# Raw-tile refills moved to the Pool queue, and the x transpose of the third batch in each group moved from TensorE to VectorE

A Trainium2 kernel in raw Bass, reviewed for correctness before it was run.

## The reference

~~~python
import numpy as np
import jax
import jax.numpy as jnp
def _softmax(x, axis=-1):
    return jax.nn.softmax(x, axis=axis)
def _gelu(x):
    return jax.nn.gelu(x, approximate=True)
def _silu(x):
    return jax.nn.silu(x)
def _sigmoid(x):
    return jax.nn.sigmoid(x)
def _layernorm(x, axis=-1, eps=1e-05):
    m = jnp.mean(x, axis=axis, keepdims=True)
    v = jnp.var(x, axis=axis, keepdims=True)
    return (x - m) / jnp.sqrt(v + eps)
def _scatter_add(tgt, idx, src, axis=0):
    return tgt.at[idx].add(src)
def _segment_sum(src, seg, n):
    return jax.ops.segment_sum(src, seg, n)
kernel_name = 'mk_xattn_seq_d2_seqx_r4_68b0c5'
def setup_inputs(seed: int=0):
    np.random.seed(seed)
    _w = jnp.asarray
    def _rec_inputs():
        import jax
        import jax.numpy as jnp
        _rk = jax.random.key(seed)
        x = -0.000125 + 0.9999 * jax.random.normal(jax.random.fold_in(_rk, 1), (32, 128, 1024), jnp.float32)
        _lenS = 128 - jax.random.randint(jax.random.fold_in(_rk, 7), (32,), 0, max(1, 128 // 4) + 1, jnp.int32)
        _lenS2 = 128 - jax.random.randint(jax.random.fold_in(_rk, 8), (32,), 0, max(1, 128 // 4) + 1, jnp.int32)
        _ctx_4096P = jax.random.normal(jax.random.fold_in(_rk, 11), (32, 16, 1024), jnp.float32)
        _ctx_4096c = jax.random.dirichlet(jax.random.fold_in(_rk, 511), 0.3 * jnp.ones((16,), jnp.float32), (32, 128))
        _ctx_4096t = jnp.einsum('bsk,bkd->bsd', _ctx_4096c, _ctx_4096P)
        _ctx_4096t = _ctx_4096t * jax.lax.rsqrt(jnp.mean(jnp.square(_ctx_4096t)) + 1e-12) * 0.953939
        ctx_4096 = -1.52775e-05 + 0.999936 * (_ctx_4096t + 0.3 * jax.random.normal(jax.random.fold_in(_rk, 611), (32, 128, 1024), jnp.float32))
        return (x, ctx_4096)
    x, ctx_4096 = _rec_inputs()
    def _L0_xattn_setup():
        import jax, jax.numpy as jnp
        import numpy as np
        B, C, N, H = (16, 128, 1024, 8)
        key = jax.random.key(seed)
        ks = jax.random.split(key, 10)
        s = 0.02
        return {'rgb_emb': jax.random.normal(ks[0], (B, C, N), jnp.float32), 'geo_emb': jax.random.normal(ks[1], (B, C, N), jnp.float32), 'wq_rgb': jax.random.normal(ks[2], (C, C), jnp.float32) * s, 'wk_rgb': jax.random.normal(ks[3], (C, C), jnp.float32) * s, 'wv_rgb': jax.random.normal(ks[4], (C, C), jnp.float32) * s, 'wq_point': jax.random.normal(ks[5], (C, C), jnp.float32) * s, 'wk_point': jax.random.normal(ks[6], (C, C), jnp.float32) * s, 'wv_point': jax.random.normal(ks[7], (C, C), jnp.float32) * s, 'proj_r2p': jax.random.normal(ks[8], (C, C), jnp.float32) * s, 'proj_p2r': jax.random.normal(ks[9], (C, C), jnp.float32) * s}
    _L0_xattn_all = _L0_xattn_setup()
    _L0_xattn_in = {k: v for k, v in _L0_xattn_all.items() if k in ('wq_rgb', 'wk_rgb', 'wv_rgb', 'wq_point', 'wk_point', 'wv_point', 'proj_r2p', 'proj_p2r')}
    del _L0_xattn_all
    def _L1_xattn_setup():
        import jax, jax.numpy as jnp
        import numpy as np
        NUM_HEADS = 8
        EPS = 1e-05
        def _conv1x1(W, b, t):
            return jnp.einsum('oc,bcl->bol', W, t) + b[None, :, None]
        key = jax.random.key(seed)
        ks = jax.random.split(key, 12)
        B, C, E, L = (16, 128, 128, 1024)
        s = lambda k, shape, sc=1.0: jax.random.normal(k, shape, dtype=jnp.float32) * sc
        return {'x': s(ks[0], (B, E, L)), 'y': s(ks[1], (B, C, L)), 'Wq': s(ks[2], (E, C), 0.02), 'bq': jnp.zeros((E,), jnp.float32), 'Wk': s(ks[3], (E, C), 0.02), 'bk': jnp.zeros((E,), jnp.float32), 'Wv': s(ks[4], (E, E), 0.02), 'bv': jnp.zeros((E,), jnp.float32), 'Wo': s(ks[5], (E, E), 0.02), 'bo': jnp.zeros((E,), jnp.float32), 'gn_w': jnp.ones((E,), jnp.float32), 'gn_b': jnp.zeros((E,), jnp.float32)}
    _L1_xattn_all = _L1_xattn_setup()
    _L1_xattn_in = {k: v for k, v in _L1_xattn_all.items() if k in ('Wq', 'bq', 'Wk', 'bk', 'Wv', 'bv', 'Wo', 'bo', 'gn_w', 'gn_b')}
    del _L1_xattn_all
    return {'x': x, 'ctx_4096': ctx_4096, 'L0_xattn_wq_rgb': _L0_xattn_in['wq_rgb'], 'L0_xattn_wk_rgb': _L0_xattn_in['wk_rgb'], 'L0_xattn_wv_rgb': _L0_xattn_in['wv_rgb'], 'L0_xattn_wq_point': _L0_xattn_in['wq_point'], 'L0_xattn_wk_point': _L0_xattn_in['wk_point'], 'L0_xattn_wv_point': _L0_xattn_in['wv_point'], 'L0_xattn_proj_r2p': _L0_xattn_in['proj_r2p'], 'L0_xattn_proj_p2r': _L0_xattn_in['proj_p2r'], 'L1_xattn_Wq': _L1_xattn_in['Wq'], 'L1_xattn_bq': _L1_xattn_in['bq'], 'L1_xattn_Wk': _L1_xattn_in['Wk'], 'L1_xattn_bk': _L1_xattn_in['bk'], 'L1_xattn_Wv': _L1_xattn_in['Wv'], 'L1_xattn_bv': _L1_xattn_in['bv'], 'L1_xattn_Wo': _L1_xattn_in['Wo'], 'L1_xattn_bo': _L1_xattn_in['bo'], 'L1_xattn_gn_w': _L1_xattn_in['gn_w'], 'L1_xattn_gn_b': _L1_xattn_in['gn_b']}
def reference(x, ctx_4096, L0_xattn_wq_rgb, L0_xattn_wk_rgb, L0_xattn_wv_rgb, L0_xattn_wq_point, L0_xattn_wk_point, L0_xattn_wv_point, L0_xattn_proj_r2p, L0_xattn_proj_p2r, L1_xattn_Wq, L1_xattn_bq, L1_xattn_Wk, L1_xattn_bk, L1_xattn_Wv, L1_xattn_bv, L1_xattn_Wo, L1_xattn_bo, L1_xattn_gn_w, L1_xattn_gn_b):
    import jax
    import jax.numpy as jnp
    def _L0_xattn_ref(rgb_emb, geo_emb, wq_rgb, wk_rgb, wv_rgb, wq_point, wk_point, wv_point, proj_r2p, proj_p2r):
        import jax, jax.numpy as jnp
        import numpy as np
        B, C, N, H = (16, 128, 1024, 8)
        rgb = jnp.transpose(rgb_emb, (0, 2, 1))
        geo = jnp.transpose(geo_emb, (0, 2, 1))
        b, n, c = rgb.shape
        d = c // H
        scale = d ** (-0.5)
        def heads(x, w):
            return (x @ w.T).reshape(b, n, H, d).transpose(0, 2, 1, 3)
        def xca(q, k, v):
            attn = jax.nn.softmax(jnp.einsum('bhni,bhnj->bhij', q, k) * scale, axis=-1)
            out = jnp.einsum('bhnd,bhde->bhne', v, attn)
            return out.transpose(0, 2, 1, 3).reshape(b, n, c)
        res_p2r = xca(heads(rgb, wq_rgb), heads(geo, wk_point), heads(geo, wv_point)) @ proj_p2r.T
        res_r2p = xca(heads(geo, wq_point), heads(rgb, wk_rgb), heads(rgb, wv_rgb)) @ proj_r2p.T
        rgb_att = jnp.transpose(rgb + res_p2r, (0, 2, 1))
        geo_att = jnp.transpose(geo + res_r2p, (0, 2, 1))
        return rgb_att + geo_att
    def _L1_xattn_ref(x, y, Wq, bq, Wk, bk, Wv, bv, Wo, bo, gn_w, gn_b):
        import jax, jax.numpy as jnp
        import numpy as np
        NUM_HEADS = 8
        EPS = 1e-05
        def _conv1x1(W, b, t):
            return jnp.einsum('oc,bcl->bol', W, t) + b[None, :, None]
        B, E, Lx = x.shape
        H = NUM_HEADS
        Dh = E // H
        q = _conv1x1(Wq, bq, y).reshape(B, H, Dh, -1)
        k = _conv1x1(Wk, bk, y).reshape(B, H, Dh, -1)
        v = _conv1x1(Wv, bv, x).reshape(B, H, Dh, Lx)
        scores = jnp.einsum('bhdl,bhel->bhde', q, k) / jnp.sqrt(jnp.float32(E))
        attn = jax.nn.softmax(scores, axis=-1)
        out = jnp.einsum('bhde,bhel->bhdl', attn, v).reshape(B, E, Lx)
        o = _conv1x1(Wo, bo, out) + x
        mu = jnp.mean(o, axis=(1, 2), keepdims=True)
        var = jnp.var(o, axis=(1, 2), keepdims=True)
        o_hat = (o - mu) * jax.lax.rsqrt(var + EPS)
        return o_hat * gn_w[None, :, None] + gn_b[None, :, None]
    x = _L0_xattn_ref(x, ctx_4096, L0_xattn_wq_rgb, L0_xattn_wk_rgb, L0_xattn_wv_rgb, L0_xattn_wq_point, L0_xattn_wk_point, L0_xattn_wv_point, L0_xattn_proj_r2p, L0_xattn_proj_p2r)
    x = _L1_xattn_ref(x, ctx_4096, L1_xattn_Wq, L1_xattn_bq, L1_xattn_Wk, L1_xattn_bk, L1_xattn_Wv, L1_xattn_bv, L1_xattn_Wo, L1_xattn_bo, L1_xattn_gn_w, L1_xattn_gn_b)
    return x
_drawn_inputs = setup_inputs
def setup_inputs(seed=0):
    import zlib
    import numpy as np
    out = dict(_drawn_inputs(seed))
    spreads = {'L1_xattn_bq': (0.0, 0.622),
     'L1_xattn_bk': (0.0, 0.62),
     'L1_xattn_bv': (0.0, 0.8),
     'L1_xattn_bo': (0.0, 0.1),
     'L1_xattn_gn_w': (1.0, 0.2),
     'L1_xattn_gn_b': (0.0, 0.1)}
    factors = {'L0_xattn_wq_rgb': 8.0,
     'L0_xattn_wk_rgb': 8.0,
     'L0_xattn_wv_rgb': 5.76,
     'L0_xattn_wq_point': 8.0,
     'L0_xattn_wk_point': 8.0,
     'L0_xattn_wv_point': 6.109,
     'L0_xattn_proj_r2p': 5.615,
     'L0_xattn_proj_p2r': 5.841,
     'L1_xattn_Wq': 3.15,
     'L1_xattn_Wk': 2.889}
    for name, (base, spread) in spreads.items():
        noise = np.random.default_rng([zlib.crc32(name.encode()), seed]).standard_normal(out[name].shape)
        drawn = base * np.exp(spread * noise) if base else spread * noise
        out[name] = jnp.asarray(drawn.astype(out[name].dtype))
    for name, factor in factors.items():
        out[name] = (out[name] * factor).astype(out[name].dtype)
    return out
~~~

## The kernel before

This version passed the check below.

Parts that the change does not touch are left out, as marked.

~~~python
import concourse.bass as bass
from concourse import mybir
from concourse.alu_op_type import AluOpType as ALU
from contextlib import ExitStack
B, C, N, H = 32, 128, 1024, 8
EPS = 1e-5
PAIRS = B // 2
CH = N // C
HC = CH // 2
HALF = N // 2
QUADS = 4
H64 = C // 2
W32 = 32
XC = C + 1
GW = XC + C
TB = 4
PIECES = 4
WARM = 2
NEG = -1e30
WNAMES = ["kpT", "qpT", "kT", "qrT", "krT", "qT", "vp", "vr", "oT", "ppT", "prT", "v", "bk_rows", "bq_rows"]
VNAMES = ["bq", "bo", "gn_w", "gn_b"]
def cross_attention_pair_kernel(nc, x, y, weights, vectors, quad_rows, consts, out):
    f32, f32r = mybir.dt.float32, mybir.dt.float32r
    ACT = mybir.ActivationFunctionType
    AX = mybir.AxisListType
    ctx = ExitStack()
    with ctx:
        def sb(name, shape, dt=f32):
            return ctx.enter_context(nc.sbuf_tensor(name, shape, dt))
        def pb(name, shape):
            return ctx.enter_context(nc.psum_tensor(name, shape, f32))
        def sem(name):
            return ctx.enter_context(nc.semaphore(name))
# ... lines 34 to 45 left out
        def w(name):
            return wt[:, WNAMES.index(name), :]
        def col(name):
            k = VNAMES.index(name)
            return vec[:, k:k + 1]
        nbq = sb("nbq", [C, 1])
        mask6 = sb("mask6", [C, 6, W32])
        raw = [sb(f"raw{n}", [C, 2, N]) for n in range(4)]
        y_blocks = [sb(f"y_blocks{n}", [C, QUADS, N // QUADS]) for n in range(4)]
        x_blocks = [sb(f"x_blocks{n}", [C, QUADS, N // QUADS]) for n in range(2)]
        xy_hi = [sb(f"xy_hi{n}", [C, 2, N], f32r) for n in range(4)]
        xy_lo = [sb(f"xy_lo{n}", [C, 2, N], f32r) for n in range(4)]
        t = [sb(f"t{n}", [C, CH, GW]) for n in range(TB)]
        gram = sb("gram", [C, 2, GW])
        u12 = sb("u12", [C, 2, 2, C])
        u3 = sb("u3", [C, 2, C])
        sk = sb("sk", [C, 2, C])
        smax = sb("smax", [C, 6])
        ssum = sb("ssum", [C, 6])
# ... lines 65 to 87 left out
        res = [sb(f"res{n}", [C, N]) for n in range(4)]
        tpx = [pb(f"tpx{n}", [C, HC, C]) for n in range(2)]
        gacc = pb("gacc", [C, HALF])
        mid = pb("mid", [C, 2, HALF])
# ... lines 92 to 94 left out
        pstat = stat[:, 8:12].rearrange("p (b m) -> p b m", m=2)
        gacc_b = [gacc[:, 0:GW], stat[:, H64:H64 + GW]]
        oacc = [pb(f"oacc{n}", [C, HALF]) for n in range(2)]
        tail = [tpx[i].rearrange("p m r -> p (m r)") for i in range(2)]
        u12_bank, u3_bank = (mid0, tail[0]), (mid1, tail[1])
        sc = [bank[:, k:k + 6 * W32].rearrange("p (i c) -> p i c", c=W32) for bank, k in ((mid0, 0), (tail[1], 2 * C))]
        probs = [bank[:, k:k + 6 * W32].rearrange("p (i c) -> p i c", c=W32) for bank, k in ((mid0, 6 * W32), (tail[0], 0))]
        abv_s = [bank[:, 12 * W32:12 * W32 + 2] for bank in (mid0, tail[0])]
        o_next = [oacc, [gacc, oacc[0]]]
        o_last = [tail, [oacc[1], gacc]]
        y_early = [oacc, [mid0, mid1], oacc, oacc]
        consts_in = sem("consts_in")
        weights_in = sem("weights_in")
        x_in = [sem(f"x_in{n}") for n in range(4)]
        y_in = [sem(f"y_in{n}") for n in range(4)]
        blocks_in = [sem(f"blocks_in{n}") for n in range(4)]
        x_blocks_in = [sem(f"x_blocks_in{n}") for n in range(2)]
        x_half_in = [sem(f"x_half_in{n}") for n in range(2)]
        y_half_in = [sem(f"y_half_in{n}") for n in range(2)]
        stored = [sem(f"stored{n}") for n in range(4)]
        prepared = sem("prepared")
        attn_zero = sem("attn_zero")
        warm_set = sem("warm_set")
        ones_set = sem("ones_set")
        x_transposed = [sem(f"x_transposed{n}") for n in range(2)]
        y_early_done = sem("y_early_done")
        xt_ready = [sem(f"xt_ready{n}") for n in range(2)]
        yt_ready = sem("yt_ready")
        gram_done = sem("gram_done")
# ... lines 124 to 171 left out
        final_norm_ready = sem("final_norm_ready")
        def steps(eng, step):
            step(0, 0, True, False, False, False)
            step(0, 1, True, True, False, False)
            step(1, 0, True, True, True, False)
            step(1, 1, True, True, True, True)
            with eng.Fori(2, PAIRS // 2) as i:
                step(i, 0, True, True, True, True)
                step(i, 1, True, True, True, True)
            step(PAIRS // 2, 0, False, True, True, True)
            step(PAIRS // 2, 1, False, False, True, True)
        def before(h, u):
            return (h - 1, 0) if u == 1 else (h - 2, 1)
        BOTH = slice(0, 2)
        QUAD_ORDER = (0, 2, 1, 3)
        block = ctx.enter_context(nc.Block())
        @block.sync
        def _(sp):
            def load_x(h, n):
                sp.dma_start(raw[n][:, 0, :], x[4 * h + n]).then_inc(x_in[n], 16)
            def load_y(h, n):
                sp.dma_start(raw[n][:, 1, :], y[4 * h + n]).then_inc(y_in[n], 16)
            def load_blocks(h, n):
                blocks = y[4 * h + n].rearrange("(i c) (a m) -> a c i m", c=W32, a=QUADS)
                for a in QUAD_ORDER:
                    sp.dma_start(y_blocks[n][W32 * a:W32 * (a + 1), :, :], blocks[a]).then_inc(blocks_in[n], 16)
            def load_x_blocks(h, u):
                blocks = x[4 * h + 2 * u + 1].rearrange("(i c) (a m) -> a c i m", c=W32, a=QUADS)
                for a in QUAD_ORDER:
                    sp.dma_start(x_blocks[u][W32 * a:W32 * (a + 1), :, :], blocks[a]).then_inc(x_blocks_in[u], 16)
            sp.dma_start(cst[:, :], consts).then_inc(consts_in, 16)
            for i in range(2):
                cols = slice(HALF * i, HALF * (i + 1))
                sp.dma_start(raw[0][:, 0, cols], x[0][:, cols]).then_inc(x_half_in[i], 16)
                sp.dma_start(raw[0][:, 1, cols], y[0][:, cols]).then_inc(y_half_in[i], 16)
            load_x(0, 1)
            load_y(0, 1)
            sp.dma_start(vec[:, :], vectors).then_inc(weights_in, 16)
            sp.dma_start(quad[:, :, :], quad_rows).then_inc(weights_in, 16)
            sp.dma_start(wt[:, :, :], weights).then_inc(weights_in, 16)
            k = WNAMES.index("prT")
            sp.dma_start(w_rot[0:H64, :, :], weights[H64:C, k:k + 2, :]).then_inc(weights_in, 16)
            sp.dma_start(w_rot[H64:C, :, :], weights[0:H64, k:k + 2, :]).then_inc(weights_in, 16)
            for n in range(2, 4):
                load_x(0, n)
                load_y(0, n)
            load_blocks(1, 0)
            load_blocks(1, 1)
            load_x_blocks(1, 0)
            def raw_free(h, u, b):
                n = 4 * h + 2 * u + b
                sp.wait_ge(split_hi, 2 * n + 2)
                sp.wait_ge(split_lo, 2 * n + 2)
                if isinstance(n, int) and n < 4:
                    sp.wait_ge(y_early_done, 2 * n + 2)
                    sp.wait_ge(x_transposed[b], n - b + 2)
                elif b == 0:
                    sp.wait_ge(x_transposed[0], n + 2)
            def refill_raw(h, u, b):
                raw_free(h, u, b)
                load_x(h + 1, 2 * u + b)
                load_y(h + 1, 2 * u + b)
            def refill_blocks(h, u, b):
                n = 4 * h + 2 * u + b
                sp.wait_ge(yt_ready, 2 * n + 2)
                load_blocks(h + 1, 2 * u + b)
                if b == 1:
                    sp.wait_ge(xt_ready[1], n + 1)
                    load_x_blocks(h + 1, u)
            def store(h, u, b):
                q = 4 * h + 2 * u + b - 4
                sp.wait_ge(normed, q + 3)
                if q == B - 3:
                    sp.wait_ge(half_normed, 1)
                if q == B - 1:
                    sp.wait_ge(last_normed, 1)
                sp.dma_start(out[q], res[2 * u + b][:, :]).then_inc(stored[2 * u + b], 16)
            def step(h, u):
                refill_blocks(h, u, 0)
                refill_raw(h - 1 + u, 1 - u, 1)
                refill_blocks(h, u, 1)
                refill_raw(h, u, 0)
            refill_raw(0, 0, 0)
            load_blocks(1, 2)
            refill_raw(0, 0, 1)
            load_blocks(1, 3)
            load_x_blocks(1, 1)
            refill_raw(0, 1, 0)
            with sp.Fori(1, PAIRS // 2 - 1) as i:
                step(i, 0)
                step(i, 1)
            last = PAIRS // 2 - 1
            refill_raw(last - 1, 1, 1)
            store(last + 1, 0, 0)
            store(last + 1, 0, 1)
            store(last + 1, 1, 0)
            store(last + 1, 1, 1)
            for n in range(4):
                sp.wait_ge(stored[n], 16 * (B // 4 + 1))
        @block.tensor
        def _(pe):
            def warm_up():
# ... lines 274 to 276 left out
                for k in range(count):
                    pe.matmul(gacc[:, 0:C], warm[:, 0:C], warm[:, C:2 * C], start=True, stop=True)
            pe.wait_ge(warm_set, 1)
            warm_up()
            pe.wait_ge(consts_in, 16)
            pe.wait_ge(ones_set, TB)
            def x_transpose(h, u, i):
                p = 2 * h + u
                if i == 0:
                    pe.wait_ge(x_in[2 * u], 16 * (h + 1))
                if isinstance(p, int) and p == 2:
                    pe.wait_ge(xt_ready[1], 3 + i)
                pe.wait_ge(xt_ready[0], 2 * p - 1 + i)
                chunks = raw[2 * u][:, 0, :].rearrange("c (r m) -> c m r", m=CH)
                for c in range(HC):
                    mm = pe.transpose(tpx[i][:, c, :], chunks[:, HC * i + c], ident)
                mm.then_inc(x_transposed[0], 1)
            def x_transpose_early(n, i):
                if n == 0:
                    pe.wait_ge(x_half_in[i], 16)
                elif i == 0:
                    pe.wait_ge(x_in[n], 16)
                if n > 0:
                    pe.wait_ge(xt_ready[(n - 1) % 2], 2 * ((n - 1) // 2) + 1 + i)
                for c in range(HC):
                    cols = slice((HC * i + c) * C, (HC * i + c + 1) * C)
                    mm = pe.transpose(tpx[i][:, c, :], raw[n][:, 0, cols], ident)
                mm.then_inc(x_transposed[n % 2], 1)
            def y_transpose_early(n, i):
                if n == 0:
                    pe.wait_ge(y_half_in[i], 16)
                elif i == 0:
                    pe.wait_ge(y_in[n], 16)
                if n > 1:
                    pe.wait_ge(yt_ready, (1, 5)[n - 2] + i)
                bank = y_early[n][i][:, :].rearrange("p (c r) -> p c r", r=C)
                for c in range(HC):
                    cols = slice((HC * i + c) * C, (HC * i + c + 1) * C)
                    mm = pe.transpose(bank[:, c, :], raw[n][:, 1, cols], ident)
                mm.then_inc(y_early_done, 1)
            def gram_chunks(h, u, b, begin, end):
                slot = 2 * u + b
                n = 4 * h + slot
                tb, acc = t[slot], gacc_b[b]
                if begin % HC == 0:
                    pe.wait_ge(xt_ready[b], 2 * (2 * h + u) + begin // HC + 1)
                    pe.wait_ge(yt_ready, 2 * n + begin // HC + 1)
                if begin == 0 and not (isinstance(n, int) and n < 2):
                    pe.wait_ge(gram_ready, n - 1)
# ... lines 326 to 336 left out
            def gram_full_width(h, u, b, begin, end):
                n = 4 * h + 2 * u + b
                if begin % HC == 0:
                    pe.wait_ge(xt_ready[b], 2 * (2 * h + u) + begin // HC + 1)
                    pe.wait_ge(yt_ready, 2 * n + begin // HC + 1)
                if begin == 0 and n >= 2:
                    pe.wait_ge(gram_ready, n - 1)
# ... lines 344 to 347 left out
            def out_half(h, u, b, half, parts=range(2), banks=(oacc, oacc), bank_free=None):
# ... lines 349 to 352 left out
                if 0 in parts:
                    if half == 0:
                        if b == 0:
                            pe.wait_ge(pqhi_ready, 2 * h + u + 1)
                        pe.wait_ge(split_hi, 2 * n + 2)
                        pe.wait_ge(split_lo, 2 * n + 2)
                    if bank_free is None:
                        pe.wait_ge(o_out, 2 * n + 1 + half)
# ... lines 361 to 377 left out
            def u12_products(p, last=False):
# ... lines 379 to 382 left out
                if last:
                    pe.wait_ge(xt_ready[0], 2 * PAIRS)
                elif not (isinstance(p, int) and p < 1):
                    pe.wait_ge(c_ready, p)
# ... lines 387 to 454 left out
            def step(h, u, front, middle, back, post):
                p = 2 * h + u
                if front and not middle:
# ... lines 458 to 468 left out
                    gram_full_width(h, u, 1, 4, 8)
                elif front and not back:
                    x_transpose_early(2, 0)
                    x_transpose_early(2, 1)
# ... lines 473 to 481 left out
                    gram_full_width(h, u, 0, 0, 4)
                    gram_full_width(h, u, 0, 4, 8)
                    gram_full_width(h, u, 1, 0, 4)
                    z_operands(p - 1)
                    gram_full_width(h, u, 1, 4, 5)
                    z_products(p - 1)
                    gram_full_width(h, u, 1, 5, 8)
                    m_products(p - 1, False)
                elif front:
                    x_transpose(h, u, 0)
                    pq_products(p - 2)
                    x_transpose(h, u, 1)
                    u12_products(p - 1)
                    out_half(h - 1, u, 0, 0)
                    u3_products(p - 1)
                    if post:
                        group_moments(p - 3)
                    out_half(h - 1, u, 0, 1)
                    scores(p - 1)
                    gram_chunks(h, u, 0, 0, 4)
                    gram_chunks(h, u, 0, 4, 8)
                    if post:
                        pe.wait_ge(var_ready, p - 2)
                    gram_chunks(h, u, 1, 0, 4)
# ... lines 506 to 512 left out
                    out_half(h - 1, u, 1, 1, parts=(1,))
                elif middle:
                    n = 4 * (h - 1) + 2 * u
                    u12_products(p - 1, True)
# ... lines 517 to 531 left out
                    out_half(h - 1, u, 1, 1, parts=(1,), banks=o_next)
                else:
                    n = 4 * (h - 1) + 2 * u
                    out_half(h - 1, u, 0, 0, banks=o_last, bank_free=0)
# ... lines 536 to 540 left out
                    group_moments(p - 2, slice(0, 1))
                    out_half(h - 1, u, 1, 1, parts=(1,), banks=o_last)
                    group_moments(p - 2, slice(1, 2))
            steps(pe, step)
        @block.scalar
        def _(act):
            def xt_out(h, u, b, i):
                slot = 2 * u + b
                n = 4 * h + slot
                act.wait_ge(x_transposed[b], 2 * (2 * h + u) + i + 1)
                if i == 0 and not (isinstance(n, int) and n < TB):
                    act.wait_ge(gram_done, n - TB + 1)
                act.activation(t[slot][:, HC * i:HC * (i + 1), XC:GW], tpx[i][:, :, :], ACT.Copy)\
                    .then_inc(xt_ready[b], 1)
            def keys_times_sums(p):
                if isinstance(p, int) and p < 1:
                    act.wait_ge(weights_in, 80)
                else:
                    act.wait_ge(scores_done, p)
                act.wait_ge(gram_ready, 2 * p + 2)
                for a in range(2):
                    last = act.activation(sk[:, a, :], w("kT"), ACT.Copy, scale=gram[:, a, C:XC])
                last.then_inc(sk_ready, 1)
            def norm_scale(p, bs=BOTH):
# ... lines 565 to 591 left out
            def gram_out(p, b):
                n = 2 * p + b
                act.wait_ge(gram_done, n + 1)
                if b == 0 and not (isinstance(p, int) and p < 1):
                    act.wait_ge(u3_done, p)
                    act.wait_ge(u3_ready, p)
                    act.wait_ge(sk_ready, p)
                act.activation(gram[:, b, 0:GW], gacc_b[b][:, :], ACT.Copy).then_inc(gram_ready, 1)
            def split_high(h, u, b, s, back):
                slot = 2 * u + b
                n = 4 * h + slot
                act.wait_ge((x_in, y_in)[s][slot], 16 * (h + 1))
                if isinstance(n, int) and n == 0:
                    for half in range(2):
                        act.wait_ge((x_half_in, y_half_in)[s][half], 16)
                if s == 0 and back:
                    act.wait_ge(o_done, 2 * n - 6)
                act.activation(xy_hi[slot][:, s, :], raw[slot][:, s, :], ACT.Copy).then_inc(split_hi, 1)
            def out_to_sbuf(h, u, b, half, banks=(oacc, oacc)):
                n = 4 * h + 2 * u + b
                act.wait_ge(o_done, 2 * n + half + 1)
# ... lines 613 to 616 left out
            def normalise_last(h, u, b, halves):
                if b == 0:
                    act.wait_ge(norm_ready, 2 * h + u + 2)
                    scale, shift = nscale[:, 0:1], nbias[:, 0:1]
                else:
                    act.wait_ge(final_norm_ready, 1)
                    scale, shift = final_norm[:, 0:1], final_norm[:, 1:2]
# ... lines 624 to 640 left out
            def step(h, u, front, middle, back, post):
                p = 2 * h + u
                if front and not middle:
                    xt_out(h, u, 0, 0)
                    xt_out(h, u, 0, 1)
                    split_high(h, u, 0, 0, back)
                    xt_out(h, u, 1, 0)
                    split_high(h, u, 0, 1, back)
                    gram_out(p, 0)
                    xt_out(h, u, 1, 1)
                    split_high(h, u, 1, 0, back)
                    split_high(h, u, 1, 1, back)
                    gram_out(p, 1)
                elif front and not back:
                    xt_out(h, u, 0, 0)
                    xt_out(h, u, 0, 1)
                    keys_times_sums(p - 1)
                    u12_out(p - 1)
                    xt_out(h, u, 1, 0)
                    xt_out(h, u, 1, 1)
                    split_high(h, u, 0, 0, back)
                    exponent(p - 1)
                    gram_out(p, 0)
                    split_high(h, u, 0, 1, back)
                    z_out(p - 1)
                    gram_out(p, 1)
                elif front:
                    xt_out(h, u, 0, 0)
                    pq_high(p - 2, u)
                    xt_out(h, u, 0, 1)
                    u12_out(p - 1)
                    split_high(h - 1 + u, 1 - u, 1, 0, post)
                    keys_times_sums(p - 1)
                    out_to_sbuf(h - 1, u, 0, 0)
                    split_high(h - 1 + u, 1 - u, 1, 1, post)
                    out_to_sbuf(h - 1, u, 0, 1)
                    if post:
                        norm_scale(p - 3)
                        normalise(*before(h, u), 0)
                    exponent(p - 1)
                    if post:
                        store(*before(h, u), 0)
                        normalise(*before(h, u), 1)
                    split_high(h, u, 0, 0, back)
                    if post:
                        store(*before(h, u), 1)
                    gram_out(p, 0)
                    split_high(h, u, 0, 1, back)
                    gram_out(p, 1)
                    z_out(p - 1)
                    out_to_sbuf(h - 1, u, 1, 0)
                    out_to_sbuf(h - 1, u, 1, 1)
                elif middle:
                    u12_out(p - 1, True)
                    keys_times_sums(p - 1)
# ... lines 696 to 719 left out
        def _(dve):
# ... lines 721 to 724 left out
            for n in range(TB):
                dve.memset(t[n][:, :, C:XC], 1.0).then_inc(ones_set, 1)
            dve.memset(gate[:, 1:2], 0.0).then_inc(o_out, 2)
            dve.memset(gate[:, 2:3], 0.0).then_inc(normed, 2)
            dve.memset(gate[:, 8:9], 0.0).then_inc(x_in[0], 16)
            dve.memset(gate[:, 9:10], 0.0).then_inc(y_in[0], 16)
            dve.memset(gate[:, 7:8], 0.0).then_inc(norm_ready, 1)
            for n in range(4):
                dve.memset(gate[:, 3 + n:4 + n], 0.0).then_inc(stored[n], 16)
            dve.wait_ge(attn_zero, 2 * QUADS)
            def prepare():
                dve.wait_ge(consts_in, 16)
# ... lines 737 to 750 left out
            def y_early_out(n, i):
                dve.wait_ge(y_early_done, 2 * n + i + 1)
                dve.tensor_copy(t[n][:, HC * i:HC * (i + 1), 0:C],
                                y_early[n][i][:, :].rearrange("p (c r) -> p c r", r=C)).then_inc(yt_ready, 1)
            def y_transpose(h, u, b, i):
                slot = 2 * u + b
                n = 4 * h + slot
                if i == 0:
                    dve.wait_ge(blocks_in[slot], 16 * QUADS * h)
                    if not (isinstance(n, int) and n < TB):
                        dve.wait_ge(gram_done, n - TB + 1)
                blocks = y_blocks[slot][:, :, :].rearrange("p i (c m) -> p m i c", c=W32)
                dst = t[slot][:, HC * i:HC * (i + 1), 0:C].rearrange("p m (i c) -> p m i c", c=W32)
                dve.transpose(dst, blocks[:, HC * i:HC * (i + 1)]).then_inc(yt_ready, 1)
            def x_transpose(h, u, i):
                n = 4 * h + 2 * u + 1
                if i == 0:
                    dve.wait_ge(x_blocks_in[u], 16 * QUADS * h)
                    dve.wait_ge(gram_done, n - TB + 1)
                blocks = x_blocks[u][:, :, :].rearrange("p i (c m) -> p m i c", c=W32)
                dst = t[2 * u + 1][:, HC * i:HC * (i + 1), XC:GW].rearrange("p m (i c) -> p m i c", c=W32)
                dve.transpose(dst, blocks[:, HC * i:HC * (i + 1)]).then_inc(xt_ready[1], 1)
            def gram_mirror(p):
                dve.wait_ge(gram_ready, 2 * p + 2)
                for i, j in ((0, 3), (1, 0), (2, 0), (3, 2)):
                    rows, cols = slice(W32 * i, W32 * (i + 1)), slice(W32 * j, W32 * (j + 1))
                    last = dve.transpose(gram[rows, :, cols], gram[cols, :, rows])
                last.then_inc(gram_full, 1)
            def pq_low(p, parity):
                dve.wait_ge(pqhi_ready, p + 1)
                dve.tensor_tensor(pq_lo[parity][:, :, :, :].rearrange("p a s c -> p (a s c)"), mid1[:, :],
                                  pq_hi[parity][:, :, :, :].rearrange("p a s c -> p (a s c)").bitcast(f32),
                                  ALU.subtract).then_inc(pqlo_ready, 1)
            def half_stats(h, u, b, half):
                n = 4 * h + 2 * u + b
                dve.wait_ge(o_out, 2 * n + half + 3)
                dve.bn_stats(hstat[:, b, half, :], res[2 * u + b][:, half * HALF:(half + 1) * HALF])\
                    .then_inc(hstat_ready, 1)
            def half_stats_last(h, u, b, half):
                dve.wait_ge(o_done, 2 * (4 * h + 2 * u + b) + half + 1)
                dve.bn_stats(hstat[:, b, half, :], o_last[b][half][:, :]).then_inc(hstat_ready, 1)
            def half_moments(p, bs=BOTH):
                dve.wait_ge(hstat_ready, 4 * p + 2 * bs.stop)
                dve.memset(gate[:, 0:1], 0.0)
                for b in range(bs.start, bs.stop):
                    dve.bn_aggr(pstat[:, b, :], hstat[:, b, :, :]).then_inc(pstat_ready, 1)
            def partition_moments(p, u, bs=BOTH):
                count = p + 1 + bs.start
                dve.wait_ge(pstat_ready, 2 * p + bs.stop)
# ... lines 800 to 806 left out
                last.then_inc(mom_ready, 1)
            def variance(p, u, bs=BOTH):
                count = p + 1 + bs.start
                dve.wait_ge(stat_done, count)
# ... lines 811 to 835 left out
            def normalise_last(h, u, b, half):
                dve.wait_ge(final_norm_ready, 1)
                dve.wait_ge(stored[2 * u + b], 16 * (h + 1))
                dve.tensor_scalar(res[2 * u + b][:, half * HALF:(half + 1) * HALF], o_last[b][half][:, :],
                                  final_norm[:, 0:1], final_norm[:, 1:2], ALU.mult, ALU.add).then_inc(last_normed, 1)
            def u3_out(p, tail_banks=False):
                dve.wait_ge(u3_done, p + 1)
                for a in range(2):
# ... lines 844 to 846 left out
                last.then_inc(u3_ready, 1)
            def shift_scores(p, last=False):
                bank = sc[last]
                dve.wait_ge(scores_done, p + 1)
# ... lines 851 to 854 left out
                dve.tensor_tensor(bank[:, :, :], bank[:, :, :], smax[:, :].unsqueeze(2).broadcast_to([C, 6, W32]),
                                  ALU.subtract).then_inc(shifted, 1)
            def softmax_out(p, last=False):
                bank = probs[last]
                dve.wait_ge(exp_ready, p + 1)
# ... lines 860 to 874 left out
                dve.tensor_tensor(attn[:, :, :].rearrange("p i (s c) -> p i s c", c=W32),
                                  bank.unsqueeze(2).broadcast_to([C, 6, 2, W32]),
                                  sinv2[:, :, :].unsqueeze(3).broadcast_to([C, 6, 2, W32]), ALU.mult).then_inc(attn_ready, 1)
            def n12_out(p):
                dve.wait_ge(m12_done, p + 1)
                dve.tensor_tensor(nmat[:, 0:2, :, :].rearrange("p i a c -> p (i a) c"),
                                  mid1[:, :].rearrange("p (i c) -> p i c", c=C),
                                  ident.unsqueeze(1).broadcast_to([C, 4, C]), ALU.add)
            def n3_out(p):
                dve.wait_ge(m3_done, p + 1)
                dve.wait_ge(wo_abv_done, p + 1)
                dve.tensor_tensor(nmat[:, 2, :, :], mid0[:, 0:2 * C].rearrange("p (i c) -> p i c", c=C),
                                  ident.unsqueeze(1).broadcast_to([C, 2, C]), ALU.add).then_inc(n_ready, 1)
            def c_out(p, parity):
                dve.wait_ge(wo_abv_done, p + 1)
                dve.tensor_scalar(cshift[parity][:, :], mid0[:, 2 * C:2 * C + 2], col("bo"), None, ALU.add)\
                    .then_inc(c_ready, 1)
            def step(h, u, front, middle, back, post, ahead=True):
                p = 2 * h + u
                if front and not middle:
                    for b in range(2):
                        for i in range(2):
                            y_early_out(b, i)
                    prepare()
                    gram_mirror(p)
                elif front and not back:
                    y_early_out(2, 0)
                    y_early_out(2, 1)
                    u3_out(p - 1)
                    y_early_out(3, 0)
                    y_early_out(3, 1)
                    shift_scores(p - 1)
                    softmax_out(p - 1)
                    y_transpose(h + 1, 0, 0, 0)
                    y_transpose(h + 1, 0, 0, 1)
                    n12_out(p - 1)
                    n3_out(p - 1)
                    c_out(p - 1, 1 - u)
                    gram_mirror(p)
                elif front:
                    if post:
                        half_stats(*before(h, u), 1, 1)
                        half_moments(p - 3)
                        partition_moments(p - 3, 1 - u)
                    pq_low(p - 2, u)
                    y_transpose(h, u, 1, 0)
                    y_transpose(h, u, 1, 1)
                    u3_out(p - 1)
                    if post:
                        variance(p - 3, 1 - u)
                    x_transpose(h, u, 0)
                    shift_scores(p - 1)
                    x_transpose(h, u, 1)
                    softmax_out(p - 1)
                    half_stats(h - 1, u, 0, 0)
                    half_stats(h - 1, u, 0, 1)
                    if ahead:
                        y_transpose(h + u, 1 - u, 0, 0)
                        y_transpose(h + u, 1 - u, 0, 1)
                    gram_mirror(p)
                    half_stats(h - 1, u, 1, 0)
                    n12_out(p - 1)
                    n3_out(p - 1)
                    c_out(p - 1, 1 - u)
                elif middle:
                    half_stats(*before(h, u), 1, 1)
                    u3_out(p - 1, True)
                    half_moments(p - 3)
                    shift_scores(p - 1, True)
                    pq_low(p - 2, u)
                    softmax_out(p - 1, True)
                    partition_moments(p - 3, 1 - u)
                    half_stats(h - 1, u, 0, 0)
                    z_out_last(p - 1)
                    half_stats(h - 1, u, 0, 1)
                    n12_out(p - 1)
                    n3_out(p - 1)
                    variance(p - 3, 1 - u)
                    c_out(p - 1, 1 - u)
                    half_stats(h - 1, u, 1, 0)
                    pq_low(p - 1, 1 - u)
                    half_stats(h - 1, u, 1, 1)
                    half_moments(p - 2)
# ... lines 958 to 972 left out
            last = PAIRS // 2 - 1
            step(0, 0, True, False, False, False)
            step(0, 1, True, True, False, False)
            step(1, 0, True, True, True, False)
            step(1, 1, True, True, True, True)
            with dve.Fori(2, last) as i:
                step(i, 0, True, True, True, True)
                step(i, 1, True, True, True, True)
            step(last, 0, True, True, True, True)
            step(last, 1, True, True, True, True, ahead=False)
            step(last + 1, 0, False, True, True, True)
            step(last + 1, 1, False, False, True, True)
        @block.gpsimd
        def _(pool):
            pool.wait_ge(consts_in, 16)
            def split_low(h, u, b, s):
                slot = 2 * u + b
                pool.wait_ge(split_hi, 2 * (4 * h + slot) + s + 1)
                for c in range(PIECES):
                    cols = slice(c * N // PIECES, (c + 1) * N // PIECES)
                    piece = pool.tensor_tensor(xy_lo[slot][:, s, cols], raw[slot][:, s, cols],
                                               xy_hi[slot][:, s, cols].bitcast(f32), ALU.subtract)
                piece.then_inc(split_lo, 1)
            def deviation(p, bs=BOTH):
                pool.wait_ge(var_ready, p + 1 + bs.start)
                pool.tensor_tensor(rstd[:, bs], var[:, bs], neg_half[:, bs], ALU.pow).then_inc(rstd_ready, 1)
            def normalise_second_half(h, u, b):
                pool.wait_ge(norm_ready, 2 * h + u + 2)
                pool.tensor_scalar(res[2 * u + b][:, HALF:N], res[2 * u + b][:, HALF:N], nscale[:, b:b + 1],
                                   nbias[:, b:b + 1], ALU.mult, ALU.add).then_inc(half_normed, 1)
            def step(h, u, front, middle, back, post):
                p = 2 * h + u
                if middle and back:
                    split_low(h - 1 + u, 1 - u, 1, 0)
                    if front and post:
                        deviation(p - 3)
                    split_low(h - 1 + u, 1 - u, 1, 1)
                if front:
                    split_low(h, u, 0, 0)
                    split_low(h, u, 0, 1)
                    if not middle:
                        split_low(h, u, 1, 0)
                        split_low(h, u, 1, 1)
                elif middle:
                    deviation(p - 3)
                    deviation(p - 2)
                else:
                    deviation(p - 2, slice(0, 1))
                    normalise_second_half(h - 1, 0, 1)
                    deviation(p - 2, slice(1, 2))
            steps(pool, step)
def kernel(**inputs):
    import numpy as np
    import concourse.bacc as _bacc
    from concourse import mybir as _mybir
    from concourse.bass_utils import run_bass_kernel_spmd as _run
    a = {k: np.asarray(v) for k, v in inputs.items()}
    l0 = lambda k: a["L0_xattn_" + k]
    l1 = lambda k: a["L1_xattn_" + k]
    rows = lambda v: np.broadcast_to(v[None, :], (C, C))
# ... lines 1033 to 1038 left out
    quad_rows = np.ascontiguousarray(np.stack(
        [np.repeat(l1(k).reshape(QUADS, W32), W32, axis=0) for k in ("bk", "bv")], axis=1))
    ch = np.arange(C)
    w32 = np.arange(W32)
# ... lines 1043 to 1049 left out
    args = [nc.dram_tensor(f"in_{k}", v.shape, _mybir.dt.from_np(v.dtype), kind="ExternalInput").ap()
            for k, v in arrays.items()]
    out = nc.dram_tensor("out", (B, C, N), _mybir.dt.float32, kind="ExternalOutput").ap()
# ... lines 1053 to 1056 left out
~~~

## The change

The change takes the steady-state reloads of `raw` off the SP queue and issues them from Pool, right after the `split_low` that is the last Pool use of the tile. The reloads get their own semaphores, `x_refilled` and `y_refilled`. It also gives slot 2 its own `x_blocks` tile, so that from the second group on its x is transposed by 32x32 blocks on VectorE, as slots 1 and 3 already are. TensorE and ScalarE then handle only slot 0's x transpose, and VectorE's odd step is reordered to fit the added work.

~~~diff
--- before.py
+++ after.py
@@ -51,9 +51,9 @@
         nbq = sb("nbq", [C, 1])
         mask6 = sb("mask6", [C, 6, W32])
         raw = [sb(f"raw{n}", [C, 2, N]) for n in range(4)]
         y_blocks = [sb(f"y_blocks{n}", [C, QUADS, N // QUADS]) for n in range(4)]
-        x_blocks = [sb(f"x_blocks{n}", [C, QUADS, N // QUADS]) for n in range(2)]
+        x_blocks = {n: sb(f"x_blocks{n}", [C, QUADS, N // QUADS]) for n in (1, 2, 3)}
         xy_hi = [sb(f"xy_hi{n}", [C, 2, N], f32r) for n in range(4)]
         xy_lo = [sb(f"xy_lo{n}", [C, 2, N], f32r) for n in range(4)]
         t = [sb(f"t{n}", [C, CH, GW]) for n in range(TB)]
         gram = sb("gram", [C, 2, GW])
@@ -105,11 +105,13 @@
         y_early = [oacc, [mid0, mid1], oacc, oacc]
         consts_in = sem("consts_in")
         weights_in = sem("weights_in")
         x_in = [sem(f"x_in{n}") for n in range(4)]
+        x_refilled = [sem(f"x_refilled{n}") for n in range(4)]
+        y_refilled = [sem(f"y_refilled{n}") for n in range(4)]
         y_in = [sem(f"y_in{n}") for n in range(4)]
         blocks_in = [sem(f"blocks_in{n}") for n in range(4)]
-        x_blocks_in = [sem(f"x_blocks_in{n}") for n in range(2)]
+        x_blocks_in = {n: sem(f"x_blocks_in{n}") for n in (1, 2, 3)}
         x_half_in = [sem(f"x_half_in{n}") for n in range(2)]
         y_half_in = [sem(f"y_half_in{n}") for n in range(2)]
         stored = [sem(f"stored{n}") for n in range(4)]
         prepared = sem("prepared")
@@ -194,12 +196,12 @@
             def load_blocks(h, n):
                 blocks = y[4 * h + n].rearrange("(i c) (a m) -> a c i m", c=W32, a=QUADS)
                 for a in QUAD_ORDER:
                     sp.dma_start(y_blocks[n][W32 * a:W32 * (a + 1), :, :], blocks[a]).then_inc(blocks_in[n], 16)
-            def load_x_blocks(h, u):
-                blocks = x[4 * h + 2 * u + 1].rearrange("(i c) (a m) -> a c i m", c=W32, a=QUADS)
+            def load_x_blocks(h, n):
+                blocks = x[4 * h + n].rearrange("(i c) (a m) -> a c i m", c=W32, a=QUADS)
                 for a in QUAD_ORDER:
-                    sp.dma_start(x_blocks[u][W32 * a:W32 * (a + 1), :, :], blocks[a]).then_inc(x_blocks_in[u], 16)
+                    sp.dma_start(x_blocks[n][W32 * a:W32 * (a + 1), :, :], blocks[a]).then_inc(x_blocks_in[n], 16)
             sp.dma_start(cst[:, :], consts).then_inc(consts_in, 16)
             for i in range(2):
                 cols = slice(HALF * i, HALF * (i + 1))
                 sp.dma_start(raw[0][:, 0, cols], x[0][:, cols]).then_inc(x_half_in[i], 16)
@@ -216,29 +218,16 @@
                 load_x(0, n)
                 load_y(0, n)
             load_blocks(1, 0)
             load_blocks(1, 1)
-            load_x_blocks(1, 0)
-            def raw_free(h, u, b):
-                n = 4 * h + 2 * u + b
-                sp.wait_ge(split_hi, 2 * n + 2)
-                sp.wait_ge(split_lo, 2 * n + 2)
-                if isinstance(n, int) and n < 4:
-                    sp.wait_ge(y_early_done, 2 * n + 2)
-                    sp.wait_ge(x_transposed[b], n - b + 2)
-                elif b == 0:
-                    sp.wait_ge(x_transposed[0], n + 2)
-            def refill_raw(h, u, b):
-                raw_free(h, u, b)
-                load_x(h + 1, 2 * u + b)
-                load_y(h + 1, 2 * u + b)
+            load_x_blocks(1, 1)
             def refill_blocks(h, u, b):
                 n = 4 * h + 2 * u + b
                 sp.wait_ge(yt_ready, 2 * n + 2)
                 load_blocks(h + 1, 2 * u + b)
                 if b == 1:
                     sp.wait_ge(xt_ready[1], n + 1)
-                    load_x_blocks(h + 1, u)
+                    load_x_blocks(h + 1, 2 * u + 1)
             def store(h, u, b):
                 q = 4 * h + 2 * u + b - 4
                 sp.wait_ge(normed, q + 3)
                 if q == B - 3:
@@ -247,22 +236,20 @@
                     sp.wait_ge(last_normed, 1)
                 sp.dma_start(out[q], res[2 * u + b][:, :]).then_inc(stored[2 * u + b], 16)
             def step(h, u):
                 refill_blocks(h, u, 0)
-                refill_raw(h - 1 + u, 1 - u, 1)
+                if u == 1:
+                    sp.wait_ge(xt_ready[0], 4 * h + 4)
+                    load_x_blocks(h + 1, 2)
                 refill_blocks(h, u, 1)
-                refill_raw(h, u, 0)
-            refill_raw(0, 0, 0)
             load_blocks(1, 2)
-            refill_raw(0, 0, 1)
+            load_x_blocks(1, 2)
             load_blocks(1, 3)
-            load_x_blocks(1, 1)
-            refill_raw(0, 1, 0)
+            load_x_blocks(1, 3)
             with sp.Fori(1, PAIRS // 2 - 1) as i:
                 step(i, 0)
                 step(i, 1)
             last = PAIRS // 2 - 1
-            refill_raw(last - 1, 1, 1)
             store(last + 1, 0, 0)
             store(last + 1, 0, 1)
             store(last + 1, 1, 0)
             store(last + 1, 1, 1)
@@ -282,9 +269,9 @@
             pe.wait_ge(ones_set, TB)
             def x_transpose(h, u, i):
                 p = 2 * h + u
                 if i == 0:
-                    pe.wait_ge(x_in[2 * u], 16 * (h + 1))
+                    pe.wait_ge(x_refilled[2 * u], 16 * h)
                 if isinstance(p, int) and p == 2:
                     pe.wait_ge(xt_ready[1], 3 + i)
                 pe.wait_ge(xt_ready[0], 2 * p - 1 + i)
                 chunks = raw[2 * u][:, 0, :].rearrange("c (r m) -> c m r", m=CH)
@@ -487,11 +474,13 @@
                     z_products(p - 1)
                     gram_full_width(h, u, 1, 5, 8)
                     m_products(p - 1, False)
                 elif front:
-                    x_transpose(h, u, 0)
+                    if u == 0:
+                        x_transpose(h, u, 0)
                     pq_products(p - 2)
-                    x_transpose(h, u, 1)
+                    if u == 0:
+                        x_transpose(h, u, 1)
                     u12_products(p - 1)
                     out_half(h - 1, u, 0, 0)
                     u3_products(p - 1)
                     if post:
@@ -546,9 +535,12 @@
         def _(act):
             def xt_out(h, u, b, i):
                 slot = 2 * u + b
                 n = 4 * h + slot
-                act.wait_ge(x_transposed[b], 2 * (2 * h + u) + i + 1)
+                if isinstance(n, int) and n < 4:
+                    act.wait_ge(x_transposed[b], 2 * u + i + 1)
+                else:
+                    act.wait_ge(x_transposed[0], 2 * h + 3 + i)
                 if i == 0 and not (isinstance(n, int) and n < TB):
                     act.wait_ge(gram_done, n - TB + 1)
                 act.activation(t[slot][:, HC * i:HC * (i + 1), XC:GW], tpx[i][:, :, :], ACT.Copy)\
                     .then_inc(xt_ready[b], 1)
@@ -599,9 +591,12 @@
                 act.activation(gram[:, b, 0:GW], gacc_b[b][:, :], ACT.Copy).then_inc(gram_ready, 1)
             def split_high(h, u, b, s, back):
                 slot = 2 * u + b
                 n = 4 * h + slot
-                act.wait_ge((x_in, y_in)[s][slot], 16 * (h + 1))
+                if isinstance(h, int) and h == 0:
+                    act.wait_ge((x_in, y_in)[s][slot], 16)
+                else:
+                    act.wait_ge((x_refilled, y_refilled)[s][slot], 16 * h)
                 if isinstance(n, int) and n == 0:
                     for half in range(2):
                         act.wait_ge((x_half_in, y_half_in)[s][half], 16)
                 if s == 0 and back:
@@ -664,11 +659,13 @@
                     split_high(h, u, 0, 1, back)
                     z_out(p - 1)
                     gram_out(p, 1)
                 elif front:
-                    xt_out(h, u, 0, 0)
+                    if u == 0:
+                        xt_out(h, u, 0, 0)
                     pq_high(p - 2, u)
-                    xt_out(h, u, 0, 1)
+                    if u == 0:
+                        xt_out(h, u, 0, 1)
                     u12_out(p - 1)
                     split_high(h - 1 + u, 1 - u, 1, 0, post)
                     keys_times_sums(p - 1)
                     out_to_sbuf(h - 1, u, 0, 0)
@@ -761,16 +758,17 @@
                         dve.wait_ge(gram_done, n - TB + 1)
                 blocks = y_blocks[slot][:, :, :].rearrange("p i (c m) -> p m i c", c=W32)
                 dst = t[slot][:, HC * i:HC * (i + 1), 0:C].rearrange("p m (i c) -> p m i c", c=W32)
                 dve.transpose(dst, blocks[:, HC * i:HC * (i + 1)]).then_inc(yt_ready, 1)
-            def x_transpose(h, u, i):
-                n = 4 * h + 2 * u + 1
+            def x_transpose(h, u, b, i):
+                slot = 2 * u + b
+                n = 4 * h + slot
                 if i == 0:
-                    dve.wait_ge(x_blocks_in[u], 16 * QUADS * h)
+                    dve.wait_ge(x_blocks_in[slot], 16 * QUADS * h)
                     dve.wait_ge(gram_done, n - TB + 1)
-                blocks = x_blocks[u][:, :, :].rearrange("p i (c m) -> p m i c", c=W32)
-                dst = t[2 * u + 1][:, HC * i:HC * (i + 1), XC:GW].rearrange("p m (i c) -> p m i c", c=W32)
-                dve.transpose(dst, blocks[:, HC * i:HC * (i + 1)]).then_inc(xt_ready[1], 1)
+                blocks = x_blocks[slot][:, :, :].rearrange("p i (c m) -> p m i c", c=W32)
+                dst = t[slot][:, HC * i:HC * (i + 1), XC:GW].rearrange("p m (i c) -> p m i c", c=W32)
+                dve.transpose(dst, blocks[:, HC * i:HC * (i + 1)]).then_inc(xt_ready[b], 1)
             def gram_mirror(p):
                 dve.wait_ge(gram_ready, 2 * p + 2)
                 for i, j in ((0, 3), (1, 0), (2, 0), (3, 2)):
                     rows, cols = slice(W32 * i, W32 * (i + 1)), slice(W32 * j, W32 * (j + 1))
@@ -910,9 +908,9 @@
                     n12_out(p - 1)
                     n3_out(p - 1)
                     c_out(p - 1, 1 - u)
                     gram_mirror(p)
-                elif front:
+                elif front and u == 0:
                     if post:
                         half_stats(*before(h, u), 1, 1)
                         half_moments(p - 3)
                         partition_moments(p - 3, 1 - u)
@@ -921,17 +919,41 @@
                     y_transpose(h, u, 1, 1)
                     u3_out(p - 1)
                     if post:
                         variance(p - 3, 1 - u)
-                    x_transpose(h, u, 0)
+                    x_transpose(h, u, 1, 0)
                     shift_scores(p - 1)
-                    x_transpose(h, u, 1)
+                    x_transpose(h, u, 1, 1)
+                    softmax_out(p - 1)
+                    half_stats(h - 1, u, 0, 0)
+                    half_stats(h - 1, u, 0, 1)
+                    y_transpose(h, 1, 0, 0)
+                    y_transpose(h, 1, 0, 1)
+                    gram_mirror(p)
+                    half_stats(h - 1, u, 1, 0)
+                    n12_out(p - 1)
+                    n3_out(p - 1)
+                    c_out(p - 1, 1 - u)
+                    x_transpose(h, 1, 0, 0)
+                elif front:
+                    half_stats(*before(h, u), 1, 1)
+                    pq_low(p - 2, u)
+                    half_moments(p - 3)
+                    partition_moments(p - 3, 1 - u)
+                    x_transpose(h, u, 0, 1)
+                    y_transpose(h, u, 1, 0)
+                    u3_out(p - 1)
+                    variance(p - 3, 1 - u)
+                    y_transpose(h, u, 1, 1)
+                    x_transpose(h, u, 1, 0)
+                    shift_scores(p - 1)
+                    x_transpose(h, u, 1, 1)
                     softmax_out(p - 1)
                     half_stats(h - 1, u, 0, 0)
                     half_stats(h - 1, u, 0, 1)
                     if ahead:
-                        y_transpose(h + u, 1 - u, 0, 0)
-                        y_transpose(h + u, 1 - u, 0, 1)
+                        y_transpose(h + 1, 0, 0, 0)
+                        y_transpose(h + 1, 0, 0, 1)
                     gram_mirror(p)
                     half_stats(h - 1, u, 1, 0)
                     n12_out(p - 1)
                     n3_out(p - 1)
@@ -992,36 +1014,63 @@
                     cols = slice(c * N // PIECES, (c + 1) * N // PIECES)
                     piece = pool.tensor_tensor(xy_lo[slot][:, s, cols], raw[slot][:, s, cols],
                                                xy_hi[slot][:, s, cols].bitcast(f32), ALU.subtract)
                 piece.then_inc(split_lo, 1)
+            def refill_raw(h, u, b):
+                slot = 2 * u + b
+                n = 4 * h + slot
+                pool.wait_ge(split_lo, 2 * n + 2)
+                if isinstance(n, int) and n < 4:
+                    pool.wait_ge(y_early_done, 2 * n + 2)
+                    pool.wait_ge(x_transposed[b], n - b + 2)
+                elif b == 0 and u == 0:
+                    pool.wait_ge(x_transposed[0], 2 * h + 4)
+                pool.dma_start(raw[slot][:, 0, :], x[4 * (h + 1) + slot]).then_inc(x_refilled[slot], 16)
+                pool.dma_start(raw[slot][:, 1, :], y[4 * (h + 1) + slot]).then_inc(y_refilled[slot], 16)
             def deviation(p, bs=BOTH):
                 pool.wait_ge(var_ready, p + 1 + bs.start)
                 pool.tensor_tensor(rstd[:, bs], var[:, bs], neg_half[:, bs], ALU.pow).then_inc(rstd_ready, 1)
             def normalise_second_half(h, u, b):
                 pool.wait_ge(norm_ready, 2 * h + u + 2)
                 pool.tensor_scalar(res[2 * u + b][:, HALF:N], res[2 * u + b][:, HALF:N], nscale[:, b:b + 1],
                                    nbias[:, b:b + 1], ALU.mult, ALU.add).then_inc(half_normed, 1)
-            def step(h, u, front, middle, back, post):
+            def step(h, u, front, middle, back, post, ahead=2):
                 p = 2 * h + u
                 if middle and back:
                     split_low(h - 1 + u, 1 - u, 1, 0)
                     if front and post:
                         deviation(p - 3)
                     split_low(h - 1 + u, 1 - u, 1, 1)
+                    if ahead > 0:
+                        refill_raw(h - 1 + u, 1 - u, 1)
                 if front:
                     split_low(h, u, 0, 0)
                     split_low(h, u, 0, 1)
+                    if ahead > 1:
+                        refill_raw(h, u, 0)
                     if not middle:
                         split_low(h, u, 1, 0)
                         split_low(h, u, 1, 1)
+                        refill_raw(h, u, 1)
                 elif middle:
                     deviation(p - 3)
                     deviation(p - 2)
                 else:
                     deviation(p - 2, slice(0, 1))
                     normalise_second_half(h - 1, 0, 1)
                     deviation(p - 2, slice(1, 2))
-            steps(pool, step)
+            last = PAIRS // 2 - 1
+            step(0, 0, True, False, False, False)
+            step(0, 1, True, True, False, False)
+            step(1, 0, True, True, True, False)
+            step(1, 1, True, True, True, True)
+            with pool.Fori(2, last) as i:
+                step(i, 0, True, True, True, True)
+                step(i, 1, True, True, True, True)
+            step(last, 0, True, True, True, True, ahead=1)
+            step(last, 1, True, True, True, True, ahead=0)
+            step(last + 1, 0, False, True, True, True, ahead=0)
+            step(last + 1, 1, False, False, True, True, ahead=0)
 def kernel(**inputs):
     import numpy as np
     import concourse.bacc as _bacc
     from concourse import mybir as _mybir
~~~

## The check

The check is the build for the chip, then a run in the instruction-level simulator with its race detector on. The run must end, and the outputs must be finite and agree with the reference within bounds. The ways it can end:

A. it passes
B. a data race: two accesses to the same memory (SBUF, PSUM or DRAM) that nothing orders, a PSUM bank conflict among them
C. a semaphore race: a wait that different increments can meet, or an increment or clear that is not ordered with a wait and can change what the wait sees
D. deadlock or hang: instructions wait on each other for ever, whether the build finds the cycle, the simulator stops, or the run times out
E. NaN or inf turns up in an output or on the way
F. wrong values: finite, but they differ from the reference by more than the check allows
G. a read of memory that was never written or still holds another tile's data, or an access out of bounds
H. the build refuses the kernel: no space, an operand or instruction that the hardware rules do not allow, or a check of the builder such as low-precision accumulation
I. the chip stops the program with an error

## The review, before the run

**Shared counter `xt_ready[0]` (least trusted logic).** From h=1 it is raised by ScalarE for slot 0 (to 4h+1, 4h+2) and by VectorE for slot 2 (to 4h+3, 4h+4). A wait could be met by the wrong engine if these two could swap.
- VectorE after ScalarE: `x_transpose(h, 1, 0, 0)` follows `gram_mirror(p)`, which waits `gram_ready` for 2p+2. ScalarE raises that in `gram_out`, after its `xt_out` in program order.
- ScalarE after VectorE: the next group's `xt_out` follows `gram_out(2h+1, 0)`. That waits for the slot 2 gram, before which TensorE waited for `xt_ready[0]` at 4h+4.
- The increments are therefore totally ordered on every trip. `gram_chunks`, the SP wait `4 * h + 4` and the tail wait `2 * PAIRS` = 32 all match.

**`x_transposed[0]`.** Group 0 gives 4, and each later group gives 2. The ScalarE wait `2 * h + 3 + i` gives 5 and 6 at h=1. The Pool wait `2 * h + 4` gives 6. Both are right. For n < 4, `2 * u + i + 1` and `n - b + 2` also match.

**`tpx` reuse.** `pe.wait_ge(xt_ready[0], 2 * p - 1 + i)` with p=2h is 4h-1+i. ScalarE's last read of `tpx[i]` raised the count to 4h-3+i, so the wait is stronger than needed. It cannot block, because the previous step's gram already needed 4h. At p=2 the extra `xt_ready[1]` wait covers batch 3.

**`raw` overwritten by the Pool DMA.**
- Its readers are ScalarE `split_high`, Pool `split_low`, and TensorE for slot 0 and the early batches.
- Dropping the explicit `split_hi` wait is safe. `split_low(..., 1)` waited for `split_hi` at 2n+2, and `refill_raw` then waits for `split_lo` at 2n+2.
- Slot 2 needs no TensorE wait for h≥1, since TensorE no longer reads `raw[2]` then. Early batches keep `y_early_done` and `x_transposed`.

**Refill counts.**
- Pool issues batches 0 and 1 in step (0,0), 2 in (0,1), 3 and 4 in (1,0), and so on. `ahead=1` at (7,0) leaves only `refill_raw(6,1,1)`, which loads batch 31.
- Each slot gets seven refills, and the last waits are for 16*7.
- The next refill of a slot is issued only after the previous one was consumed. The sharing hazard in the Trainium skill's "DMA: Bandwidth & Descriptors", where two DMAs in flight fill one count, does not arise.
- The h=0 waits keep `x_in` and `y_in`, including the memset increment for slot 0.

**`x_blocks[2]`.** Four loads of 16 meet the wait `16 * QUADS * h`. SP reloads only after `xt_ready[0]` reaches 4h+4, when both halves have been read. The last load is for h=7, issued at i=6.

**Writes to `t[2]`.** `gram_done` ≥ n-3 = 4h-1 covers batch 4h-2, the previous user. The layout is column r*8+m on row r, the same as y in that slot, so the gram pairs matching samples.

**Deadlock.** Every refill is issued about one step before its consumer. Pool's only new outside waits are for TensorE work of the same step or earlier. SP's order matches VectorE's consumption: `yt_ready` 8h+6, `xt_ready[0]` 4h+4, then slot 3.

**VectorE reorder.** `pq_low` now precedes `half_moments`. It waits on `pqhi_ready`, whose producers head their own engines' steps. `pstat` shares the `stat` bank with the second gram. It is still written only after `half_stats(..., 1, 1)`, which waits for a ScalarE copy later than `gram_out(p-1, 1)`. The next gram there still waits `var_ready`.

**Lost indirect ordering.** ScalarE no longer starts odd steps with `xt_out`. `pq_high` depends on TensorE work at the same place, so nothing visible is lost.

**Space (the remaining doubt).** One more `x_blocks` tile costs 4 KiB per partition. The visible large tiles, from `raw` to `res`, total about 178 KiB. Weights, `pq_hi`/`pq_lo`, `nmat` and the hidden tiles add roughly 25 to 29 KiB. The Trainium skill's "SBUF — State Buffer" gives about 208 KiB usable, so this is tight but probably fits.

Chances: A 0.75, B 0.06, C 0.05, D 0.04, E 0.01, F 0.02, G 0.01, H 0.05, I 0.01.

Forecast: A

## The result

The version passed the check. It also gave the right result on a Trainium2 chip.

## Which parts matter

Each of these was run through the same check:

- the change without its part at lines 286 to 603 (from `pe.wait_ge(x_in[2 * u], 16 * (h + 1))`) of the kernel before: deadlocked ("DeadlockException: Deadlock detected! / simulate(): machine quiescent with 14 timeline(s) still parked — deadlock: /   core 0 I-1590: parked on SemWait { wait: SyncWait { sync_type: semaphore, id: 137, ant_name: Some("x_transposed0"), wait_mode: sem_ge_imm, wait_value: Some(5), wait_reg: None }, receive_overhead_ns: 4 }")

## Why

The version passed. One run with a part left out is shown. The rest below is reading, consistent with the pass but not separately tested.

**Which semaphore a refill raises (decided by a run).** Pool's refills raise `x_refilled` and `y_refilled`, so `x_in` never grows again after group 0. By its line range, the left-out part covers the TensorE and ScalarE waits and both of TensorE's `if u == 0`.
- In TensorE's code, step (1,0) opens with `x_transpose(h, u, 0)`. Its old wait is `pe.wait_ge(x_in[2 * u], 16 * (h + 1))`, that is 32. `x_in[0]` only ever gets 16, from `dve.memset(gate[:, 8:9], 0.0).then_inc(x_in[0], 16)`.
- In ScalarE's code, step (1,0) opens with `xt_out(h, u, 0, 0)`, which waits for `x_transposed[0]` at 5. Groups so far gave 4: two halves each for batches 0 and 2.
- So ScalarE waits for TensorE, and TensorE waits for an increment that no code issues. The message shows the ScalarE end, `x_transposed0` at 5. The TensorE end is inferred.

The old and new `xt_out` formulas both give 5 at h=1, so this run does not test the new formula. At h=2 the old one asks for 9, while group 2 brings the count only to 8. Leaving it alone should also hang (not run).

**The shared `xt_ready[0]`.** ScalarE raises it for slot 0 and VectorE for slot 2.
- VectorE's first half follows `gram_mirror(p)`, which waits on `gram_ready`. ScalarE's `gram_out` comes after its `xt_out`.
- ScalarE's next `xt_out` follows a `gram_out` that needs the slot 2 gram, which needed 4h+4.

Had `x_transpose(h, 1, 0, 0)` been placed ahead of `gram_mirror(p)`, this link would be gone. Another one would have to be found, such as the wait on `exp_ready` in `softmax_out(p - 1)`, since ScalarE's `exponent(p - 1)` also comes after its `xt_out`. Without any such link a count could be met by the wrong engine (not run).

**Overwriting `raw`.** `pool.wait_ge(split_lo, 2 * n + 2)` covers Pool's own reads. It also covers ScalarE's, since `split_low` waited on `split_hi`. Pool program order alone should not be relied on. The Trainium skill's "GPSIMD Engine Reference" says consecutive Pool instructions are not a barrier between the eight cores, and asks for a wait on the completion semaphore where one instruction reads what another core wrote. A DMA that overwrites what the cores may still be reading is taken here as a like case. TensorE's reads are covered for slot 0 by `pool.wait_ge(x_transposed[0], 2 * h + 4)`. The old `n + 2` would ask for 10 at h=2, where 8 is reached (not run).

**Refill counts.** Every slot gets seven refills, h=0 to 6. The largest wait is 16*7. `ahead=1` at (7,0) leaves only `refill_raw(6, 1, 1)`.

**`x_blocks[2]`.** SP reloads it only after `sp.wait_ge(xt_ready[0], 4 * h + 4)`, when VectorE has read both halves. VectorE waits `16 * QUADS * h` before reading.

**Space.** One more 4 KiB tile per partition was accepted by the build.

The runs do not settle whether any single wait, inside that bundle or outside it, is strictly necessary. Several hidden lines also take part in these chains.

## On a chip

The version also gave the right result on a Trainium2 chip, so correctness is not open for that run. The pass says nothing of speed. DMAs issued from Pool have their descriptors held back while VectorE runs a 2-port mode, and no timing is shown.

## The review in hindsight

The forecast of A was right. The deciding step was following each shared counter through the loop with numbers. It split `x_transposed[0]` into 4 for group 0 and 2 for each later group, and matched `2 * h + 3 + i` and `2 * h + 4` to that. It also ordered the two writers of `xt_ready[0]` through `gram_mirror` and `gram_out`. The statement that "The h=0 waits keep `x_in` and `y_in`" marks the boundary that the left-out run exposes: past h=0 those counters no longer grow.

One statement can be made more exact: "Every refill is issued about one step before its consumer". For slot 0, `refill_raw(h, u, 0)` ends Pool's step (h,0) and the consuming `x_transpose` opens TensorE's step (h+1,0), so one whole step lies between them, and the step numbers differ by two. In the steady state the step numbers of the other slots also differ by two. The conclusion of no deadlock stands.

The space estimate ended at "tight but probably fits". That was a fair limit, since several tiles are in lines left out, and the build closed it.

## What to carry to other kernels

When a load moves to a new semaphore, find every wait on the old one and recompute it. If nothing else raises the old counter it stops growing, and a wait left behind hangs at the first trip that needs more. When fewer instructions raise a counter, recompute every formula on it at several trips, past the first steady one: here the old and new formulas agree at h=1 and part at h=2. A DMA issued from Pool over a tile that Pool has just read needs a wait that covers that work's completion or an explicit drain, not program order alone, and the reads by other engines have to be covered as well.
